# A change to a kernel

A Trainium2 kernel in raw Bass. Each change is traced through the code before it is run; then its result is given, and at the end why.

## The inputs

From the reference program:

~~~python
kernel_name = 'mk_seq_postln_d1_jaxref_r8_0adee2'
~~~

The reference program's inputs, by name, type and shape:

~~~text
L0_attn_x: float32 [4, 1024, 128]
L0_attn_Wq: float32 [128, 128]
L0_attn_Wk: float32 [128, 128]
L0_attn_Wv: float32 [128, 128]
L0_attn_Wo: float32 [128, 128]
L0_attn_Wg1: float32 [128, 8]
L0_attn_Wg2: float32 [8, 128]
L0_attn_ln_w: float32 [128]
L0_attn_ln_b: float32 [128]
L0_ffn_gate_w: float32 [128, 8]
L0_ffn_Wg: float32 [8, 128, 352]
L0_ffn_Wu: float32 [8, 128, 352]
L0_ffn_Wd: float32 [8, 352, 128]
L0_ffn_Sg: float32 [128, 176]
L0_ffn_Su: float32 [128, 176]
L0_ffn_Sd: float32 [176, 128]
~~~

## The kernel

This version passes the check below. Parts that the changes do not touch are left out, as marked.

~~~python
import math
from contextlib import ExitStack
import numpy as np
import concourse.bass as bass
from concourse import mybir
TOKENS, CH, HEADS, HD = 4096, 128, 16, 8
P = 128
H = P // 2
TILES = TOKENS // P
SEQ = 1024
BATCH_TILES = SEQ // P
EPS = 1e-5
U = 4
EXPERTS, TOP, INNER, SHARED = 8, 2, 352, 176
IC = 3
SC = 2
SLOTS = 2 * P
REGION = TOKENS + SLOTS
SLOT_TILES = (TOP * TOKENS + EXPERTS * (SLOTS - 1)) // SLOTS
DUMMY = SLOT_TILES - TOP * TOKENS // SLOTS
ROW = 132
DEST, WEIGHT = 128, 129
R = 4
QUADS = TILES // R
XR, KR, TR, VR, GR, SR = 4, 4, 3, 5, 3, 3
LAST_STEP = TILES + 5
SHARED_FROM = TILES + 1
SPLIT_FROM = 10
FINALS, FT = 8, TILES // 8
DEVIATION_CUTS = (0, 2, 4, 6, 7, 8)
DEVIATION_LAG = 1
FINALS_ON_ACT = 6
YROWS = TOP * TOKENS + (EXPERTS + DUMMY) * SLOTS
FAR_BELOW = -3.0e38
def constants():
    f = np.float32
    d = HD
    inv = (f(1.0) / np.power(f(10000.0), np.arange(0, d, 2, dtype=f) / f(d))).astype(f)
    ang = (np.arange(SEQ, dtype=f)[:, None] * inv[None, :]).astype(f).astype(np.float64)
    cos = np.concatenate([np.cos(ang), np.cos(ang)], -1)
    sin = np.concatenate([-np.sin(ang), np.sin(ang)], -1)
    tab = lambda a: np.tile(a.reshape(BATCH_TILES, P, d).transpose(1, 0, 2), (1, TOKENS // SEQ, 1)).reshape(P, TILES * d)
    row = np.arange(P)
    tri = (row[:, None] % H) <= np.arange(H)[None, :]
    own = (row[:, None] // HD) == (row[None, :] // HD)
    center = 0.5 * (np.eye(P) - 1.0 / P)
    parts = {"cos": tab(cos), "sin": tab(sin), "tri": tri, "own": own, "center": center, "identity": np.eye(P),
             "spread": (row[:, None] % 32) // HD == np.arange(4)[None, :],
             "countdown": np.tile(EXPERTS - np.arange(EXPERTS)[None, :], (P, 1)),
             "first": np.tile(np.arange(EXPERTS)[None, :] * REGION, (P, 1)),
             "row": np.arange(P)[:, None],
             "small": np.tile(np.array([[CH * EPS, EPS, -0.5]]), (P, 1))}
    at, n = {}, 0
    for k, a in parts.items():
        at[k] = (n, a.shape[1]); n += a.shape[1]
    return np.concatenate([np.asarray(a, f) for a in parts.values()], 1), at
def index_constants():
    p = np.arange(P)[:, None, None]
    pairs = (np.arange(TOP)[None, None, :] * TOKENS + np.arange(TILES)[None, :, None] * P + p).reshape(P, -1)
    return pairs.astype(np.int32)
def pad_rows():
    rows = np.zeros(((EXPERTS + DUMMY) * SLOTS, ROW), np.int32)
    rows[:, DEST] = TOP * TOKENS + np.arange(len(rows))
    return rows.view(np.float32)
def half_constants():
    r = np.arange(P)
    first = np.where(r[:, None] == 0, np.arange(EXPERTS)[None, :] * REGION, 0)
    return np.concatenate([r[:, None] < r[None, :], np.ones((P, P)), first], 1).astype(np.float16)
_, CONST_AT = constants()
CONST_W = sum(w for _, w in CONST_AT.values())
def build(nc, x, xT, Wqkv, Wg1T, Wg2, Wo, ln, gate_w, Wg, Wu, Wd, Sgu, Sd, consts, halves, indices, pads, out):
    f32, f16, i32, u32 = mybir.dt.float32, mybir.dt.float16, mybir.dt.int32, mybir.dt.uint32
    ALU, ACT, AX = mybir.AluOpType, mybir.ActivationFunctionType, mybir.AxisListType
    ctx = ExitStack()
    with ctx:
        sb = lambda n, s, d=f32: ctx.enter_context(nc.sbuf_tensor(n, s, d))
        ps = lambda n, s, d=f32: ctx.enter_context(nc.psum_tensor(n, s, d))
        sem = lambda n: ctx.enter_context(nc.semaphore(n))
        const_sb = sb("const_sb", [P, CONST_W])
        C = lambda k: const_sb[:, CONST_AT[k][0]:CONST_AT[k][0] + CONST_AT[k][1]]
# ... lines 81 to 98 left out
        x_sb = sb("x_sb", [P, TILES, P])
# ... lines 100 to 141 left out
        FFN_LOADS = 16 * (3 + 2 + IC)
# ... lines 143 to 166 left out
        y0 = x1_flat[:, 0:TILES * P].rearrange("p (t c) -> p t c", c=P)
        y1 = x1_flat[:, TILES * P:2 * TILES * P].rearrange("p (t c) -> p t c", c=P)
        final_parts = sb("final_parts", [P, TILES, 6])
        final_mean_var = sb("final_mean_var", [P, TILES, 2])
        final_var = sb("final_var", [P, TILES])
        final_inverse = sb("final_inverse", [P, TILES])
        final_shift = sb("final_shift", [P, TILES])
        rows = nc.dram_tensor("rows", [(EXPERTS + 1) * REGION, ROW], f32).ap()
        ydram = nc.dram_tensor("ydram", [YROWS, P], f32).ap()
        b_in = ps("b_in", [P, 512])
        b_turn = ps("b_turn", [P, 512])
        b_es = ps("b_es", [P, 4, 512])
        b_o = ps("b_o", [P, 512])
        b_p = ps("b_p", [P, 512])
        products_ps = b_es[:, 3, 256:512]
        outT = b_o[:, 0:P]
        gate_ps = b_turn[:, 2 * P:3 * P]
        projected_out = b_p[:, 0:2 * P]
        x1T_ps = b_p[:, 2 * P:3 * P]
        logits_ps = b_p[:, 3 * P:3 * P + R * EXPERTS]
        rank_ps = b_p[:, 3 * P + R * EXPERTS:3 * P + 2 * R * EXPERTS]
        ends_ps = b_p[:, 3 * P + 2 * R * EXPERTS:3 * P + (2 * R + 1) * EXPERTS]
        countdown_ps = b_p[:, 3 * P + (2 * R + 1) * EXPERTS:3 * P + (2 * R + 2) * EXPERTS]
        shared_up_banks = [b_es[:, n, :] for n in range(4)]
        shared_y = [b_in[:, :], b_turn[:, :]]
        slots_T_ps = b_in[:, 0:SLOTS]
        y_ps = b_p[:, 0:SLOTS]
        up_banks = [(b_es[:, 0, :], b_es[:, 1, :], b_es[:, 2, :]), (b_es[:, 3, :], b_turn[:, :], b_o[:, :])]
        weights_loaded = sem("weights_loaded")
        x_loaded = sem("x_loaded")
        indices_loaded = sem("indices_loaded")
        ffn_loaded = sem("ffn_loaded")
        warm_zeroed = sem("warm_zeroed")
        setup_act = sem("setup_act")
        setup_products = sem("setup_products")
        setup_dve = sem("setup_dve")
        setup_pool = sem("setup_pool")
        weights_padded = sem("weights_padded")
        weights_hi_done = sem("weights_hi_done")
        weights_lo_done = sem("weights_lo_done")
        projected = sem("projected")
        qk_silu_done = sem("qk_silu_done")
        v_done = sem("v_done")
# ... lines 210 to 245 left out
        table_loaded = sem("table_loaded")
        fill_rows_stored = sem("fill_rows_stored")
        dummy_rows_stored = sem("dummy_rows_stored")
        shared_gate_done = sem("shared_gate_done")
        shared_up_done = sem("shared_up_done")
        shared_silu_done = sem("shared_silu_done")
        shared_hidden_done = sem("shared_hidden_done")
        shared_y_done = sem("shared_y_done")
        shared_added = sem("shared_added")
        slots_turned = sem("slots_turned")
        slots_hi_done = sem("slots_hi_done")
        slots_copied = sem("slots_copied")
        meta_copied = sem("meta_copied")
        hidden_done = sem("hidden_done")
        expert_y_done = sem("expert_y_done")
        first_half_added = sem("first_half_added")
        first_added = sem("first_added")
        second_added = sem("second_added")
        final_stats = sem("final_stats")
        final_moments = sem("final_moments")
        final_var_eps = sem("final_var_eps")
        final_recip = sem("final_recip")
        final_rstd = sem("final_rstd")
        normalised = sem("normalised")
        last_normalised = sem("last_normalised")
        out_stored = sem("out_stored")
        xT_loaded = [sem(f"xT_loaded{k}") for k in range(XR)]
        expert_up_done = [sem(f"expert_up_done{c}") for c in range(IC)]
        expert_silu_done = [sem(f"expert_silu_done{c}") for c in range(IC)]
        energies_done = sem("energies_done")
        masked = [sem(f"masked{r}") for r in range(2)]
        slots_loaded = [sem(f"slots_loaded{k}") for k in range(U)]
        rows_scattered = [sem(f"rows_scattered{k}") for k in range(R)]
        yscaled = [sem(f"yscaled{k}") for k in range(U)]
        y_scattered = [sem(f"y_scattered{k}") for k in range(U)]
        results_loaded = [sem(f"results_loaded{k}") for k in range(FINALS)]
        block = ctx.enter_context(nc.Block())
        def tile(t):
            return 0 <= t < TILES
        def quad_routed(s):
            t = s - 5
            return t // R if tile(t) and t % R == R - 1 else None
        def rank_step(g):
            return R * g + R - 1 + 5 + (2 if g < QUADS - 1 else 1)
        def quad_ranked(s):
            return next((g for g in range(QUADS) if rank_step(g) == s), None)
        def quad_second(s):
            return quad_routed(s - 1) if quad_routed(s - 1) != QUADS - 1 and quad_routed(s) != QUADS - 1 else quad_routed(s)
        def slot_steps(eng, body, n, after, peel):
            for i in range(peel):
                for j in range(U):
                    body(i, j)
            with eng.Fori(peel, n // U) as i:
                for j in range(U):
                    body(i, j)
            for step in range(n // U * U, n + after):
                body(step // U, step % U)
        def exists(t, n=SLOT_TILES):
            return not isinstance(t, int) or 0 <= t < n
        def stage(i, j, lag):
            k = j + lag
            return exists(U * i + k), U * i + k, k % U, i + k // U
        @block.sync
        def _(sp):
# ... lines 310 to 316 left out
            for b in range(4):
                sp.dma_start(x_sb[:, 8 * b:8 * b + 8, :], x[SEQ * b:SEQ * (b + 1), :].rearrange("(t p) c -> p t c", p=P)).then_inc(x_loaded, 16)
            sp.dma_start(rows[EXPERTS * REGION:EXPERTS * REGION + DUMMY * SLOTS, :], pads[EXPERTS * SLOTS:, :]).then_inc(dummy_rows_stored, 16)
            w_down_chunks = w_down[:, :, :].rearrange("p e (c h) -> p e c h", c=IC)
# ... lines 321 to 349 left out
            def load(i, j):
                t = U * i + j
                at = sp.value_load(tile_list[0:1, bass.ds(2 * t, 1)], min_val=0, max_val=EXPERTS * REGION + (DUMMY - 1) * SLOTS)
                at = sp.snap(at)
                if exists(t - U):
                    sp.wait_ge(slots_turned, t - U + 1)
                    sp.wait_ge(meta_copied, t - U + 1)
                    sp.wait_ge(table_loaded, 16)
                sp.dma_start(slot_rows[:, j, :, :], rows[bass.ds(at, SLOTS), :].rearrange("(b p) w -> p b w", p=P)).then_inc(slots_loaded[j], 16)
            slot_steps(sp, load, SLOT_TILES, 0, 2)
            for k in range(U):
                sp.wait_ge(y_scattered[k], 32 * ((SLOT_TILES - k + U - 1) // U))
            for q in range(FINALS):
                for c, dst in enumerate((y0, y1)):
                    sp.dma_start(dst[:, FT * q:FT * q + FT, :], ydram[c * TOKENS + q * FT * P:c * TOKENS + (q + 1) * FT * P, :]
                                 .rearrange("(t p) c -> p t c", p=P)).then_inc(results_loaded[q], 16)
            for q in range(FINALS):
                if q < FINALS_ON_ACT:
                    sp.wait_ge(normalised, FT * (q + 1))
                else:
                    sp.wait_ge(last_normalised, FT * (q - FINALS_ON_ACT + 1))
                sp.dma_start(out[q * FT * P:(q + 1) * FT * P, :].rearrange("(t p) c -> p t c", p=P), x_sb[:, FT * q:FT * q + FT, :]).then_inc(out_stored, 16)
            sp.wait_ge(out_stored, 16 * FINALS)
        @block.tensor
        def _(pe):
            pe.wait_ge(weights_loaded, 128)
            def proj(t):
                if not tile(t):
                    return
                pe.wait_ge(xT_loaded[t % XR], 16 * (t // XR + 1))
                if tile(t - 1):
                    pe.wait_ge(v_done, t)
                x_t = xT_ring[:, t % XR, :]
                nc.tensor.matmul(b_in[:, 0:3 * P], x_t, w_raw[:, :], start=True, stop=True)
                for c in range(2):
                    for h in range(2):
# ... lines 386 to 389 left out
            def turn(t):
                if not tile(t):
                    return
                pe.wait_ge(roped_done, t + 1)
                if tile(t - 1):
                    pe.wait_ge(turns_copied, t); pe.wait_ge(gate_tanh_done, t)
                nc.tensor.matmul(gate_ps, w_gate[:, :], xT_ring[:, t % XR, :], start=True, stop=True)
                nc.tensor.transpose(b_turn[:, 0:P], roped[:, t % KR, P:2 * P], C("identity"))
                nc.tensor.transpose(b_turn[:, P:2 * P], roped[:, t % KR, 0:P], C("identity")).then_inc(turned, 1)
            def energies(t):
                if not tile(t):
# ... lines 401 to 412 left out
            def products_of(t):
                if not tile(t):
                    return
                pe.wait_ge(v_done, t + 1)
                if tile(t - 1):
                    pe.wait_ge(products_masked, t)
                k = t % KR
                nc.tensor.matmul(products_ps, roped[:, k, P:2 * P], v_rows[:, k, :, :].rearrange("p a n -> p (a n)"), start=True, stop=True).then_inc(products_done, 1)
            def attend(t):
                if not tile(t):
# ... lines 423 to 481 left out
                    last = nc.tensor.transpose(x1T_ps, x1_rows[:, s - 4, 0, 0:P], C("identity"))
# ... lines 483 to 486 left out
            def shared_up(q):
                for c in range(SC):
                    if q:
                        pe.wait_ge(shared_hidden_done, 2 * q - 1 + c)
                    for gu in range(2):
# ... lines 492 to 495 left out
                        nc.tensor.matmul(bank, w, xl, start=False, stop=False)
                        nc.tensor.matmul(bank, wlo, xh, start=False, stop=True).then_inc(shared_up_done if gu else shared_gate_done, 1)
            def shared_down(q):
                k = q % 2
                pe.wait_ge(shared_hidden_done, 2 * q + 2)
                if q >= 2:
                    pe.wait_ge(shared_added, q - 1)
                for n in range(4):
                    o = shared_y[k][:, n * P:(n + 1) * P]
                    nc.tensor.matmul(o, shared_hidden_T[:, k, 0, n * P:(n + 1) * P], shared_w_down[:, 0, :], start=True, stop=False)
                    mm = nc.tensor.matmul(o, shared_hidden_T[0:SHARED - P, k, 1, n * P:(n + 1) * P], shared_w_down[0:SHARED - P, 1, :], start=False, stop=True)
                mm.then_inc(shared_y_done, 1)
# ... lines 508 to 522 left out
            nc.tensor.matmul(b_p[:, P:2 * P], g1T[:, :], g2[:, :], start=True, stop=True)
            nc.tensor.matmul(b_p[:, 2 * P:3 * P], ln_b_cols[:, :], wo[:, :], start=True, stop=True).then_inc(setup_products, 1)
            proj(1)
            pe.wait_ge(setup_act, 4)
# ... lines 527 to 543 left out
            def slot_turn(i, j, lag):
                ok, t, k, r = stage(i, j, lag)
                if not ok:
                    return
                pe.wait_ge(slots_loaded[k], 16 * (r + 1))
                if exists(t - 1):
                    pe.wait_ge(slots_copied, t)
                for b in range(2):
                    mm = nc.tensor.transpose(slots_T_ps[:, b * P:(b + 1) * P], slot_rows[:, k, b, 0:P], C("identity"))
                mm.then_inc(slots_turned, 1)
            def expert_of(t):
                return pe.value_load(tile_list[0:1, bass.ds(2 * t + 1, 1)], min_val=0, max_val=EXPERTS - 1)
            def up(i, j, e):
                t = U * i + j
                pe.wait_ge(slots_copied, t + 1)
                for c in range(IC):
                    for gu in range(2):
# ... lines 561 to 567 left out
            def down(i, j, lag, e):
                ok, t, k, r = stage(i, j, lag)
                if not ok:
                    return
                pe.wait_ge(hidden_done, t + 1)
                if exists(t - 1):
                    pe.wait_ge(yscaled[(j + lag - 1) % U], i + (j + lag - 1) // U + 1)
                for b in range(2):
                    for c in range(IC):
                        n = min(P, INNER - c * P)
                        mm = nc.tensor.matmul(y_ps[:, b * P:(b + 1) * P], hidden_T[0:n, k % 2, c, b * P:(b + 1) * P],
                                              w_down_flat[0:n, bass.ds(e * (IC * P) + c * P, P)], start=(c == 0), stop=(c == IC - 1))
                mm.then_inc(expert_y_done, 1)
            slot_turn(0, 0, 0)
            owner = [None] * U
            def experts(i, j):
                t = U * i + j
                last_owner = owner[j - 1] if j else (expert_of(t - 1) if exists(t - 1) else None)
                if exists(t):
                    owner[j] = expert_of(t)
                    up(i, j, owner[j])
                slot_turn(i, j, 1)
                down(i, j, -1, last_owner)
            slot_steps(pe, experts, SLOT_TILES, 1, 2)
        @block.scalar
        def _(act):
            act.dma_start(g1T[:, :], Wg1T).then_inc(weights_loaded, 16)
            act.dma_start(g2[:, :], Wg2).then_inc(weights_loaded, 16)
            act.dma_start(half[:, :], halves).then_inc(weights_loaded, 16)
            act.dma_start(router_w[:, :], gate_w).then_inc(weights_loaded, 16)
            act.wait_ge(warm_zeroed, 1)
            nc.scalar.activation(squares_out[:, 0:1], silu_warm[:, :], ACT.Silu)
            act.wait_ge(weights_loaded, 128)
            nc.scalar.activation(rhs2[:, 0:P], C("center"), ACT.Copy).then_inc(setup_act, 1)
            def silu_qk(t):
                act.wait_ge(projected, t + 1)
                if tile(t - KR):
                    act.wait_ge(cos_done, t - KR + 1); act.wait_ge(sin_done, t - KR + 1)
                nc.scalar.activation(qk[:, t % KR, :], b_in[:, 0:2 * P], ACT.Silu).then_inc(qk_silu_done, 1)
            def v_copy(t):
                if tile(t - KR):
# ... lines 609 to 617 left out
            def turns_copy(t):
# ... lines 619 to 623 left out
                for j in range(4):
                    nc.scalar.activation(turns[:, t % TR, j * P:(j + 1) * P], b_turn[:, P:2 * P], ACT.Copy, scale=C("spread")[:, j:j + 1])
                nc.scalar.activation(turns[:, t % TR, 4 * P:6 * P], b_turn[:, 0:2 * P], ACT.Copy).then_inc(turns_copied, 1)
                if tile(t - GR):
                    act.wait_ge(gated, t - GR + 1)
                nc.scalar.activation(gate_tanh[:, t % GR, :], gate_ps, ACT.Tanh, scale=0.5).then_inc(gate_tanh_done, 1)
            def x1T_hi(t):
                if not tile(t):
                    return
                nc.scalar.activation(x1T[:, 0, t * P:(t + 1) * P], x1T_ps, ACT.Copy).then_inc(x1T_hi_done, 1)
            def squares(t):
                if not tile(t):
                    return
                if tile(t - 1):
                    act.wait_ge(squares_summed, t)
                if tile(t - 2):
                    act.wait_ge(var_eps_done, t - 1)
                nc.scalar.activation(squares_out[:, :], projected_out[:, 0:P], ACT.Square, accum_out=stat[:, t % 2, 0:1]).then_inc(squares_summed, 1)
            def normalise(t):
                if not tile(t):
                    return
                act.wait_ge(x1_shift_done, t + 1)
                both = x_plus[:, t % 2, :].unsqueeze(1).broadcast_to([P, TOP, P])
                nc.scalar.activation(x1_rows[:, t, :, 0:P], both, ACT.Identity, scale=rstd[:, 1 - t % 2, 1:2], bias=x1_shift[:, t % 2:t % 2 + 1]).then_inc(x1_done, 1)
            def weigh(g):
                act.wait_ge(gap_done, g + 1)
                nc.scalar.activation(gap_tanh[:, :], gap[:, g % 2, :], ACT.Tanh, scale=0.5).then_inc(gap_tanh_done, 1)
                act.wait_ge(gap_tanh_done, g + 1)
                for c in range(TOP):
                    ins = nc.scalar.activation(x1_rows[:, R * g:R * g + R, c, WEIGHT:WEIGHT + 1], gap_tanh[:, :].unsqueeze(2), ACT.Copy,
                                               scale=(0.5, -0.5)[c], bias=0.5)
                ins.then_inc(weighed, 1)
            def split(e):
                if e < 0:
                    act.wait_ge(ffn_loaded, FFN_LOADS)
                    nc.scalar.activation(shared_hi[:, :, 0:SHARED], shared_staged[:, :, :], ACT.Copy).then_inc(weights_hi_done, 1)
                else:
                    nc.scalar.activation(w_hi[:, e, :, 0:INNER], ffn_staged[:, e, :, :], ACT.Copy).then_inc(weights_hi_done, 1)
            def shared(q):
                for c in range(SC):
                    act.wait_ge(shared_gate_done, 2 * q + c + 1)
                    if q >= 2:
                        act.wait_ge(shared_hidden_done, 2 * (q - 2) + c + 1)
                    elif q == 0 and c == 0:
                        act.wait_ge(attended, TILES)
                    nc.scalar.activation(shared_silu_T[:, q % 2, c, :], shared_up_banks[c], ACT.Silu).then_inc(shared_silu_done, 1)
            act.wait_ge(setup_pool, 4)
            silu_qk(0); v_copy(0)
            act.wait_ge(setup_products, 1)
            nc.scalar.activation(w_gate[:, :], b_p[:, P:2 * P], ACT.Copy).then_inc(setup_act, 1)
            nc.scalar.activation(rhs2[:, P:], b_p[:, 0:P], ACT.Copy, scale=math.sqrt(CH)).then_inc(setup_act, 1)
            nc.scalar.activation(bias_row[:, :], b_p[:, 2 * P:3 * P], ACT.Copy).then_inc(setup_act, 1)
            silu_qk(1); v_copy(1)
            turns_copy(0)
# ... lines 678 to 700 left out
            def slots_hi(i, j, lag):
                ok, t, k, r = stage(i, j, lag)
                if not ok:
                    return
                act.wait_ge(slots_turned, t + 1)
                nc.scalar.activation(slots_T[:, k % 2, 0, :], slots_T_ps, ACT.Copy).then_inc(slots_hi_done, 1)
            def silu(i, j, c):
                t = U * i + j
                if exists(t - 2) and c == 0:
                    act.wait_ge(hidden_done, t - 1)
                act.wait_ge(expert_up_done[c], t + 1)
                nc.scalar.activation(silu_gate[:, j % 2, c, :], up_banks[j % 2][c][:, 0:SLOTS], ACT.Silu).then_inc(expert_silu_done[c], 1)
            def scale(i, j, lag):
                ok, t, k, r = stage(i, j, lag)
                if not ok:
                    return
                act.wait_ge(expert_y_done, t + 1); act.wait_ge(meta_copied, t + 1)
                if exists(t - U):
                    act.wait_ge(y_scattered[k], 32 * r)
                for b in range(2):
                    ins = nc.scalar.activation(scaled_y[:, k, b, :], y_ps[:, b * P:(b + 1) * P], ACT.Copy, scale=slot_meta[:, k, b, 1:2])
                ins.then_inc(yscaled[k], 1)
            slots_hi(0, 0, 0)
            def experts(i, j):
                if exists(U * i + j):
                    for c in range(IC):
                        silu(i, j, c)
                slots_hi(i, j, 1)
                scale(i, j, -1)
            slot_steps(act, experts, SLOT_TILES, 1, 2)
            for q in range(FINALS_ON_ACT):
                act.wait_ge(final_rstd, 1 + sum(p <= q for p in DEVIATION_CUTS[1:]))
                for t in range(FT * q, FT * q + FT):
                    nc.scalar.activation(x_sb[:, t, :], x_sb[:, t, :], ACT.Identity, scale=final_inverse[:, t:t + 1],
                                         bias=final_shift[:, t:t + 1]).then_inc(normalised, 1)
        @block.vector
        def _(dve):
            dve.wait_ge(weights_loaded, 128)
            nc.vector.tensor_scalar(wo_scaled[:, :], wo[:, :], ln_w_b[:, 0:1], None, ALU.mult).then_inc(setup_dve, 1)
            nc.vector.memset(ones[:, :], 1.0).then_inc(setup_dve, 1)
            dve.wait_ge(setup_dve, 2)
            nc.vector.tensor_scalar(ln_b_cols[:, :], ones[:, :], ln_w_b[:, 1:2], None, ALU.mult).then_inc(setup_dve, 1)
            def rope_cos(t):
                if not tile(t):
                    return
                dve.wait_ge(qk_silu_done, t + 1)
                if tile(t - KR):
                    dve.wait_ge(turned, t - KR + 1)
                    dve.wait_ge(products_done, t - KR + 1)
                cos = const_sb[:, CONST_AT["cos"][0] + t * HD:CONST_AT["cos"][0] + (t + 1) * HD].unsqueeze(1).broadcast_to([P, 2 * HEADS, HD])
                nc.vector.tensor_tensor(roped[:, t % KR, :].rearrange("p (h d) -> p h d", d=HD),
                                        qk[:, t % KR, :].rearrange("p (h d) -> p h d", d=HD), cos, ALU.mult).then_inc(cos_done, 1)
            def rope_add(t):
                if not tile(t):
                    return
                dve.wait_ge(cos_done, t + 1); dve.wait_ge(sin_done, t + 1)
                nc.vector.tensor_tensor(roped[:, t % KR, :], roped[:, t % KR, :], turned_qk[:, t % 2, :], ALU.add).then_inc(roped_done, 1)
            def mask(t, r):
                if not tile(t):
                    return
                dve.wait_ge(products_done if r else energies_done, t + 1)
                if tile(t - 2):
                    dve.wait_ge(attended, t - 1)
                tri = C("tri").unsqueeze(1).unsqueeze(1).broadcast_to([P, 2, 4, H])
                nc.vector.tensor_tensor(masked_energies[:, t % 2, 2 * r:2 * r + 2, :].rearrange("p c (b n) -> p c b n", n=H),
                                        b_es[:, 2 * r:2 * r + 2, 0:256].rearrange("p c (b n) -> p c b n", n=H), tri, ALU.mult).then_inc(masked[r], 1)
            def mask_products(t):
                if not tile(t):
                    return
                dve.wait_ge(products_done, t + 1)
                if tile(t - 2):
                    dve.wait_ge(attended, t - 1); dve.wait_ge(state_added, t - 1 - (t - 1) // BATCH_TILES)
                nc.vector.tensor_tensor(products[:, t % 2, :, :], products_ps.rearrange("p (a n) -> p a n", a=2),
                                        C("own").unsqueeze(1).broadcast_to([P, 2, P]), ALU.mult).then_inc(products_masked, 1)
            def gate(t):
                if not tile(t):
                    return
                dve.wait_ge(attended, t + 1); dve.wait_ge(gate_tanh_done, t + 1)
                if tile(t - 2):
                    dve.wait_ge(bank_p_written, t - 1)
                nc.vector.scalar_tensor_tensor(out=gated_out[:, t % 2, :], in0=gate_tanh[:, t % GR, :], scalar=1.0, in1=outT,
                                               op0=ALU.add, op1=ALU.mult).then_inc(gated, 1)
            def add_x(t):
                if not tile(t):
# ... lines 785 to 790 left out
                nc.vector.scalar_tensor_tensor(out=x_plus[:, t % 2, :], in0=projected_out[:, P:2 * P], scalar=rstd[:, t % 2, 0:1], in1=x_sb[:, t, :],
                                               op0=ALU.mult, op1=ALU.add).then_inc(x_summed, 1)
            def x1_shifted(t):
                if not tile(t):
                    return
                dve.wait_ge(powers_done, t + 2); dve.wait_ge(x1_moments, t + 1)
                nc.vector.scalar_tensor_tensor(out=x1_shift[:, t % 2:t % 2 + 1], in0=stat[:, 1 - t % 2, 1:2], scalar=-1.0, in1=rstd[:, 1 - t % 2, 1:2],
                                               op0=ALU.mult, op1=ALU.mult).then_inc(x1_shift_done, 1)
            def x_stats(t):
                if not tile(t):
                    return
                dve.wait_ge(x_summed, t + 1)
                nc.vector.bn_stats(moment_parts[:, t % 2, :], x_plus[:, t % 2, :]).then_inc(x1_stats, 1)
            def x_moments(t):
                if not tile(t):
                    return
                dve.wait_ge(x1_stats, t + 1)
                nc.vector.bn_aggr(stat[:, 1 - t % 2, 1:3], moment_parts[:, t % 2, :]).then_inc(x1_moments, 1)
            def x1T_lo(t):
                if not tile(t):
                    return
                dve.wait_ge(x1T_hi_done, t + 1)
                nc.vector.tensor_tensor(x1T[:, 1, t * P:(t + 1) * P], x1T_ps, x1T[:, 0, t * P:(t + 1) * P], ALU.subtract).then_inc(x1T_lo_done, 1)
            link = [0]
            def route(ins):
                link[0] += 1
                ins.then_inc(route_step, 1)
                dve.wait_ge(route_step, link[0])
# ... lines 819 to 821 left out
            def choose_first(g):
                dve.wait_ge(bank_p_written, R * g + R - 1 + 5 - 1)
                route(nc.vector.tensor_reduce(top_logits[:, 0, :], logits, AX.X, ALU.max))
                route(nc.vector.tensor_tensor(is_top[:, :, :], logits, wide(top_logits[:, 0, :]), ALU.is_equal))
                route(nc.vector.tensor_tensor(is_top[:, :, :], is_top[:, :, :], countdown, ALU.mult))
                route(nc.vector.tensor_reduce(top_score[:, :], is_top[:, :, :], AX.X, ALU.max))
                route(nc.vector.tensor_tensor(one_hot[:, g % 2, 0, :, :], countdown, wide(top_score[:, :]), ALU.is_equal))
                nc.vector.scalar_tensor_tensor(out=rest_logits[:, :, :], in0=one_hot[:, g % 2, 0, :, :], scalar=FAR_BELOW, in1=logits,
                                               op0=ALU.mult, op1=ALU.add).then_inc(logits_read, 1)
            def choose_second(g):
                dve.wait_ge(logits_read, g + 1)
                route(nc.vector.tensor_reduce(top_logits[:, 1, :], rest_logits[:, :, :], AX.X, ALU.max))
                route(nc.vector.tensor_tensor(is_top[:, :, :], rest_logits[:, :, :], wide(top_logits[:, 1, :]), ALU.is_equal))
                route(nc.vector.tensor_tensor(is_top[:, :, :], is_top[:, :, :], countdown, ALU.mult))
                route(nc.vector.tensor_reduce(top_score[:, :], is_top[:, :, :], AX.X, ALU.max))
                route(nc.vector.tensor_tensor(one_hot[:, g % 2, 1, :, :], countdown, wide(top_score[:, :]), ALU.is_equal))
# ... lines 838 to 846 left out
            def locate(g):
                dve.wait_ge(bank_p_written, rank_step(g) - 1)
                nc.vector.tensor_tensor(picked_places[:, :, :, :], one_hot[:, g % 2, :, :, :],
                                        rank_ps.rearrange("p (t e) -> p t e", e=EXPERTS).unsqueeze(1).broadcast_to([P, TOP, R, EXPERTS]),
                                        ALU.mult).then_inc(rank_read, 1)
                dve.wait_ge(rank_read, g + 1)
                with nc.allow_low_precision("whole numbers below 2^24, exact in either type"):
                    nc.vector.tensor_reduce(place[:, g, :, :], picked_places[:, :, :, :], AX.X, ALU.add).then_inc(placed, 1)
            def shared_add(q):
                dve.wait_ge(shared_y_done, q + 1)
                nc.vector.tensor_tensor(x_sb[:, R * q:R * q + R, :], shared_y[q % 2].rearrange("p (t c) -> p t c", t=R), x1_rows[:, R * q:R * q + R, 0, 0:P],
                                        ALU.add).then_inc(shared_added, 1)
            def shared(q):
                if q == 0:
                    dve.wait_ge(attended, TILES); dve.wait_ge(x1_done, TILES - 1)
                for c in range(SC if q < QUADS else 0):
# ... lines 863 to 865 left out
                    nc.vector.tensor_tensor(shared_hidden_T[:, q % 2, c, :], shared_silu_T[:, q % 2, c, :],
                                            shared_up_banks[2 + c], ALU.mult).then_inc(shared_hidden_done, 1)
                if q:
                    shared_add(q - 1)
            table_link = [0]
            def table():
                def chain(ins):
                    table_link[0] += 1
                    ins.then_inc(table_step, 1)
                    dve.wait_ge(table_step, table_link[0])
# ... lines 876 to 903 left out
            dve.wait_ge(setup_dve, 4); dve.wait_ge(countdown_set, 1)
            nc.vector.tensor_tensor(router_w_lo[:, :], router_w[:, :], router_w_hi[:, :], ALU.subtract).then_inc(setup_dve, 1)
            nc.vector.memset(chosen[:, :, :, :], 0.0).then_inc(setup_dve, 1)
            nc.vector.memset(w_hi_rows[:, :, INNER:], 0.0).then_inc(weights_padded, 1)
# ... lines 908 to 940 left out
            def evac(i, j, lag):
                ok, t, k, r = stage(i, j, lag)
                if not ok:
                    return
                dve.wait_ge(slots_hi_done, t + 1)
                nc.vector.tensor_tensor(slots_T[:, k % 2, 1, :], slots_T_ps, slots_T[:, k % 2, 0, :], ALU.subtract).then_inc(slots_copied, 1)
                if exists(t - U):
                    dve.wait_ge(y_scattered[k], 32 * r)
                    dve.wait_ge(yscaled[k], r)
                nc.vector.tensor_copy(slot_meta[:, k, :, :].bitcast(i32), slot_rows[:, k, :, DEST:DEST + 2].bitcast(i32)).then_inc(meta_copied, 1)
            def hidden(i, j, c):
                t = U * i + j
                dve.wait_ge(expert_silu_done[c], t + 1)
                if c == 0 and exists(t - 2):
                    dve.wait_ge(expert_y_done, t - 1)
                ins = nc.vector.tensor_tensor(hidden_T[:, j % 2, c, :], silu_gate[:, j % 2, c, :], up_banks[j % 2][c][:, SLOTS:], ALU.mult)
                if c == IC - 1:
                    ins.then_inc(hidden_done, 1)
            evac(0, 0, 0)
            def experts(i, j):
                for c in range(IC):
                    hidden(i, j, c)
                evac(i, j, 1)
            slot_steps(dve, experts, SLOT_TILES, 0, 2)
            def final_scale(n):
                cols = slice(FT * DEVIATION_CUTS[n], FT * DEVIATION_CUTS[n + 1])
                dve.wait_ge(final_recip, n + 1)
                if DEVIATION_CUTS[n] >= FINALS_ON_ACT:
                    for t in range(FT * DEVIATION_CUTS[n], FT * DEVIATION_CUTS[n + 1]):
                        nc.vector.tensor_scalar(x_sb[:, t, :], x_sb[:, t, :], final_mean_var[:, t, 0:1], final_inverse[:, t:t + 1],
                                                ALU.subtract, ALU.mult).then_inc(last_normalised, 1)
                    return
                nc.vector.scalar_tensor_tensor(out=final_shift[:, cols], in0=final_mean_var[:, cols, 0], scalar=-1.0, in1=final_inverse[:, cols],
                                               op0=ALU.mult, op1=ALU.mult).then_inc(final_rstd, 1)
            for q in range(FINALS):
                a, b = FT * q, FT * (q + 1)
                if q:
                    dve.wait_ge(first_added, q)
                else:
                    dve.wait_ge(results_loaded[0], 32)
                    nc.vector.tensor_tensor(x_sb[:, a:b, :], x_sb[:, a:b, :], y0[:, a:b, :], ALU.add).then_inc(first_half_added, 1)
                    dve.wait_ge(first_half_added, 1)
                nc.vector.tensor_tensor(x_sb[:, a:b, :], x_sb[:, a:b, :], y1[:, a:b, :], ALU.add).then_inc(second_added, 1)
                dve.wait_ge(second_added, q + 1)
                for t in range(a, b):
                    nc.vector.bn_stats(final_parts[:, t, :], x_sb[:, t, :]).then_inc(final_stats, 1)
                for t in range(a, b):
                    dve.wait_ge(final_stats, t + 1)
                    nc.vector.bn_aggr(final_mean_var[:, t, :], final_parts[:, t, :]).then_inc(final_moments, 1)
                if q in DEVIATION_CUTS[1:]:
                    final_scale(DEVIATION_CUTS.index(q) - 1)
            final_scale(len(DEVIATION_CUTS) - 2)
        @block.gpsimd
        def _(pool):
            nc.gpsimd.memset(silu_warm[:, :], 0.0).then_inc(warm_zeroed, 1)
            nc.gpsimd.memset(v_spread[:, :, :, :, :], 0.0).then_inc(setup_pool, 1)
            nc.gpsimd.memset(v_rows[:, :, 1, :], 0.0).then_inc(setup_pool, 1)
            nc.gpsimd.memset(stat[:, :, :], 1.0).then_inc(setup_pool, 1)
            nc.gpsimd.memset(x1_rows[:, :, :, P:], 0.0).then_inc(setup_pool, 1)
            pool.wait_ge(weights_loaded, 128)
            def rope_sin(t):
                if not tile(t):
                    return
                pool.wait_ge(qk_silu_done, t + 1)
                if tile(t - 2):
                    pool.wait_ge(roped_done, t - 1)
                sin = const_sb[:, CONST_AT["sin"][0] + t * HD:CONST_AT["sin"][0] + (t + 1) * HD].rearrange("p (s d) -> p s d", s=2)
                sin = sin.unsqueeze(1).broadcast_to([P, 2 * HEADS, 2, HD // 2])
                swapped = bass.AP(qk, offset=(t % KR) * 2 * P + HD // 2, ap=[[KR * 2 * P, P], [HD, 2 * HEADS], [-(HD // 2), 2], [1, HD // 2]])
                nc.gpsimd.tensor_tensor(turned_qk[:, t % 2, :].rearrange("p (h s d) -> p h s d", s=2, d=HD // 2), swapped, sin, ALU.mult).then_inc(sin_done, 1)
            def add_state(t):
                if not tile(t) or (t + 1) % BATCH_TILES == 0:
                    return
                pool.wait_ge(products_masked, t + 1)
                if tile(t + 1 - SR):
                    pool.wait_ge(attended, t + 2 - SR)
                to = states[:, (t + 1) % SR, :]
                if t % BATCH_TILES == 0:
                    nc.gpsimd.tensor_copy(to, products[:, t % 2, 0, :]).then_inc(state_added, 1)
                else:
                    pool.wait_ge(state_added, t - t // BATCH_TILES)
                    nc.gpsimd.tensor_tensor(to, states[:, t % SR, :], products[:, t % 2, 0, :], ALU.add).then_inc(state_added, 1)
            def powers(s):
                if not (tile(s - 2) or tile(s - 3)):
                    return
                if tile(s - 2):
                    pool.wait_ge(squares_summed, s - 1)
                if tile(s - 3):
                    pool.wait_ge(x1_moments, s - 2)
                if tile(s - 5):
                    pool.wait_ge(x1_done, s - 4)
                small = C("small")
                nc.gpsimd.tensor_tensor(var_eps[:, :], bass.AP(stat, offset=3 * (s % 2), ap=[[6, P], [2, 2]]), small[:, 0:2], ALU.add).then_inc(var_eps_done, 1)
                pool.wait_ge(var_eps_done, s - 1)
                nc.gpsimd.tensor_tensor(rstd[:, s % 2, :], var_eps[:, :], small[:, 2:3].broadcast_to([P, 2]), ALU.pow).then_inc(powers_done, 1)
            def scatter(t, c):
                if t % R == 0 and c == 0:
                    pool.wait_ge(placed, t // R + 1); pool.wait_ge(weighed, t // R + 1); pool.wait_ge(destinations_set, 1)
                nc.gpsimd.indirect_dma_start(out=rows, out_offset=bass.IndirectOffsetOnAxis(ap=place[:, t // R, c, t % R:t % R + 1], axis=0),
                                             in_=x1_rows[:, t, c, :], in_offset=None).then_inc(rows_scattered[t % R], 16)
            def bias(g):
                if g == 0:
                    pool.wait_ge(x_loaded, 64); pool.wait_ge(setup_act, 4)
                xq = x_sb[:, R * g:R * g + R, :]
                nc.gpsimd.tensor_tensor(xq, xq, bias_row[:, :].unsqueeze(1).broadcast_to([P, R, P]), ALU.add).then_inc(x_biased, 1)
            def split(e):
                pool.wait_ge(weights_hi_done, e + 2)
                if e < 0:
                    nc.gpsimd.tensor_tensor(shared_lo[:, :, 0:SHARED], shared_staged[:, :, :], shared_hi[:, :, 0:SHARED], ALU.subtract).then_inc(weights_lo_done, 1)
                else:
                    nc.gpsimd.tensor_tensor(w_lo[:, e, :, 0:INNER], ffn_staged[:, e, :, :], w_hi[:, e, :, 0:INNER], ALU.subtract).then_inc(weights_lo_done, 1)
            for t in range(3):
                rope_sin(t)
# ... lines 1054 to 1066 left out
                    split((s - SPLIT_FROM) // 2 - 1)
                if quad_ranked(s) is not None:
                    ready += range(R * quad_ranked(s), R * quad_ranked(s) + R)
            for t in ready:
                scatter(t, 0); scatter(t, 1)
            def scatter_results(j, n):
                pool.wait_ge(table_made, 1); pool.wait_ge(yscaled[j], n)
                for b in range(2):
                    nc.gpsimd.indirect_dma_start(out=ydram, out_offset=bass.IndirectOffsetOnAxis(ap=slot_meta[:, j, b, 0:1].bitcast(u32), axis=0),
                                                 in_=scaled_y[:, j, b, :], in_offset=None).then_inc(y_scattered[j], 16)
            with pool.Fori(1, SLOT_TILES // U + 1) as n:
                for j in range(U):
                    scatter_results(j, n)
            for j in range(SLOT_TILES % U):
                scatter_results(j, SLOT_TILES // U + 1)
            def inverse_deviation(n):
                cols, small = slice(FT * DEVIATION_CUTS[n], FT * DEVIATION_CUTS[n + 1]), C("small")
                width = FT * (DEVIATION_CUTS[n + 1] - DEVIATION_CUTS[n])
                pool.wait_ge(final_moments, FT * DEVIATION_CUTS[n + 1])
                nc.gpsimd.tensor_tensor(final_var[:, cols], final_mean_var[:, cols, 1],
                                        small[:, 1:2].broadcast_to([P, width]), ALU.add).then_inc(final_var_eps, 1)
                pool.wait_ge(final_var_eps, n + 1)
                nc.gpsimd.tensor_tensor(final_inverse[:, cols], final_var[:, cols], small[:, 2:3].broadcast_to([P, width]), ALU.pow).then_inc(final_recip, 1)
            for q in range(1, FINALS):
                a, b = FT * q, FT * (q + 1)
                pool.wait_ge(results_loaded[q], 32)
                nc.gpsimd.tensor_tensor(x_sb[:, a:b, :], x_sb[:, a:b, :], y0[:, a:b, :], ALU.add).then_inc(first_added, 1)
                if q - DEVIATION_LAG in DEVIATION_CUTS[1:]:
                    inverse_deviation(DEVIATION_CUTS.index(q - DEVIATION_LAG) - 1)
            for n in range(len(DEVIATION_CUTS) - 1):
                if DEVIATION_CUTS[n + 1] + DEVIATION_LAG >= FINALS:
                    inverse_deviation(n)
def kernel(**inputs):
    import numpy as _np
    import concourse.bacc as _bacc
    from concourse import mybir as _mybir
    from concourse.bass_utils import run_bass_kernel_spmd as _run
    a = lambda n: _np.asarray(inputs["L0_attn_" + n])
    f = lambda n: _np.asarray(inputs["L0_ffn_" + n])
    x = a("x").reshape(TOKENS, CH)
    data = dict(
        x=x, xT=x.T, Wqkv=_np.concatenate([a("Wq"), a("Wk"), a("Wv")], 1), Wg1T=a("Wg1").T, Wg2=a("Wg2"), Wo=a("Wo"),
        ln=_np.stack([a("ln_w"), a("ln_b")], 1), gate_w=f("gate_w"), Wg=f("Wg"), Wu=f("Wu"), Wd=f("Wd"),
        Sgu=_np.stack([f("Sg"), f("Su")], 1), Sd=f("Sd"),
        consts=constants()[0], halves=half_constants(), indices=index_constants(), pads=pad_rows())
    nc = _bacc.Bacc("TRN2", target_bir_lowering=False, num_devices=1)
    arrays, args = {}, {}
    for name, array in data.items():
        array = _np.ascontiguousarray(array)
        arrays["in_" + name] = array
        args[name] = nc.dram_tensor("in_" + name, array.shape, _mybir.dt.from_np(array.dtype), kind="ExternalInput").ap()
    out = nc.dram_tensor("out_0", (TOKENS, CH), _mybir.dt.float32, kind="ExternalOutput").ap()
    build(nc, out=out, **args)
    r = _run(nc, [arrays], core_ids=[0])
    return _np.asarray(r.results[0]["out_0"]).reshape(4, SEQ, CH)
~~~

## The check

Each version is built for the chip and then run in the instruction-level simulator with its race detector on. The run must end, and the outputs must be finite and agree with the reference within bounds. A version can fail by a data race, a semaphore race, a deadlock, NaN or inf, wrong values, a read of memory that it has not written, or a refusal by the build. The simulator fills memory that was never written with NaN and refuses most reads of bytes that still belong to an earlier tile.

## Change 1, to the kernel above

~~~diff
--- before.py
+++ after.py
@@ -27,9 +27,7 @@
 SHARED_FROM = TILES + 1
 SPLIT_FROM = 10
 FINALS, FT = 8, TILES // 8
-DEVIATION_CUTS = (0, 2, 4, 6, 7, 8)
-DEVIATION_LAG = 1
-FINALS_ON_ACT = 6
+ACT_FINALS = (3, 3, 3, 3, 3, 3, 3, 2)
 YROWS = TOP * TOKENS + (EXPERTS + DUMMY) * SLOTS
 FAR_BELOW = -3.0e38
 def constants():
@@ -191,6 +189,7 @@
         shared_y = [b_in[:, :], b_turn[:, :]]
         slots_T_ps = b_in[:, 0:SLOTS]
         y_ps = b_p[:, 0:SLOTS]
+        sum_banks = [b_in[:, :], b_es[:, 3, :], b_turn[:, :], b_o[:, :], b_es[:, 0, :], b_es[:, 1, :], b_es[:, 2, :], b_p[:, :]]
         up_banks = [(b_es[:, 0, :], b_es[:, 1, :], b_es[:, 2, :]), (b_es[:, 3, :], b_turn[:, :], b_o[:, :])]
         weights_loaded = sem("weights_loaded")
         x_loaded = sem("x_loaded")
@@ -258,9 +257,7 @@
         meta_copied = sem("meta_copied")
         hidden_done = sem("hidden_done")
         expert_y_done = sem("expert_y_done")
-        first_half_added = sem("first_half_added")
-        first_added = sem("first_added")
-        second_added = sem("second_added")
+        results_summed = sem("results_summed")
         final_stats = sem("final_stats")
         final_moments = sem("final_moments")
         final_var_eps = sem("final_var_eps")
@@ -364,10 +361,8 @@
                     sp.dma_start(dst[:, FT * q:FT * q + FT, :], ydram[c * TOKENS + q * FT * P:c * TOKENS + (q + 1) * FT * P, :]
                                  .rearrange("(t p) c -> p t c", p=P)).then_inc(results_loaded[q], 16)
             for q in range(FINALS):
-                if q < FINALS_ON_ACT:
-                    sp.wait_ge(normalised, FT * (q + 1))
-                else:
-                    sp.wait_ge(last_normalised, FT * (q - FINALS_ON_ACT + 1))
+                on_act = sum(ACT_FINALS[:q + 1])
+                sp.wait_ge(normalised, on_act); sp.wait_ge(last_normalised, FT * (q + 1) - on_act)
                 sp.dma_start(out[q * FT * P:(q + 1) * FT * P, :].rearrange("(t p) c -> p t c", p=P), x_sb[:, FT * q:FT * q + FT, :]).then_inc(out_stored, 16)
             sp.wait_ge(out_stored, 16 * FINALS)
         @block.tensor
@@ -589,6 +584,17 @@
                 slot_turn(i, j, 1)
                 down(i, j, -1, last_owner)
             slot_steps(pe, experts, SLOT_TILES, 1, 2)
+            def group(a, q):
+                return a[:, FT * q:FT * q + FT, :].rearrange("p t c -> p (t c)")
+            pe.wait_ge(slots_copied, SLOT_TILES)
+            for q in range(FINALS):
+                if q == FINALS - 1:
+                    pe.wait_ge(yscaled[(SLOT_TILES - 1) % U], (SLOT_TILES - 1) // U + 1)
+                nc.tensor.matmul(sum_banks[q], C("identity"), group(x_sb, q), start=True, stop=False, skip_group_check=True)
+            for q in range(FINALS):
+                pe.wait_ge(results_loaded[q], 32)
+                nc.tensor.matmul(sum_banks[q], C("identity"), group(y0, q), start=False, stop=False, skip_group_check=True)
+                nc.tensor.matmul(sum_banks[q], C("identity"), group(y1, q), start=False, stop=True, skip_group_check=True).then_inc(results_summed, 1)
         @block.scalar
         def _(act):
             act.dma_start(g1T[:, :], Wg1T).then_inc(weights_loaded, 16)
@@ -728,10 +734,11 @@
                 slots_hi(i, j, 1)
                 scale(i, j, -1)
             slot_steps(act, experts, SLOT_TILES, 1, 2)
-            for q in range(FINALS_ON_ACT):
-                act.wait_ge(final_rstd, 1 + sum(p <= q for p in DEVIATION_CUTS[1:]))
-                for t in range(FT * q, FT * q + FT):
-                    nc.scalar.activation(x_sb[:, t, :], x_sb[:, t, :], ACT.Identity, scale=final_inverse[:, t:t + 1],
+            for q in range(FINALS):
+                act.wait_ge(final_rstd, q + 1)
+                for n in range(ACT_FINALS[q]):
+                    t = FT * q + n
+                    nc.scalar.activation(x_sb[:, t, :], sum_banks[q][:, n * P:(n + 1) * P], ACT.Identity, scale=final_inverse[:, t:t + 1],
                                          bias=final_shift[:, t:t + 1]).then_inc(normalised, 1)
         @block.vector
         def _(dve):
@@ -962,34 +969,25 @@
                     hidden(i, j, c)
                 evac(i, j, 1)
             slot_steps(dve, experts, SLOT_TILES, 0, 2)
-            def final_scale(n):
-                cols = slice(FT * DEVIATION_CUTS[n], FT * DEVIATION_CUTS[n + 1])
-                dve.wait_ge(final_recip, n + 1)
-                if DEVIATION_CUTS[n] >= FINALS_ON_ACT:
-                    for t in range(FT * DEVIATION_CUTS[n], FT * DEVIATION_CUTS[n + 1]):
-                        nc.vector.tensor_scalar(x_sb[:, t, :], x_sb[:, t, :], final_mean_var[:, t, 0:1], final_inverse[:, t:t + 1],
-                                                ALU.subtract, ALU.mult).then_inc(last_normalised, 1)
-                    return
+            def final_scale(q):
+                cols = slice(FT * q, FT * q + FT)
+                dve.wait_ge(final_recip, q + 1)
                 nc.vector.scalar_tensor_tensor(out=final_shift[:, cols], in0=final_mean_var[:, cols, 0], scalar=-1.0, in1=final_inverse[:, cols],
                                                op0=ALU.mult, op1=ALU.mult).then_inc(final_rstd, 1)
+                for n in range(ACT_FINALS[q], FT):
+                    t = FT * q + n
+                    nc.vector.tensor_scalar(x_sb[:, t, :], sum_banks[q][:, n * P:(n + 1) * P], final_mean_var[:, t, 0:1], final_inverse[:, t:t + 1],
+                                            ALU.subtract, ALU.mult).then_inc(last_normalised, 1)
             for q in range(FINALS):
-                a, b = FT * q, FT * (q + 1)
-                if q:
-                    dve.wait_ge(first_added, q)
-                else:
-                    dve.wait_ge(results_loaded[0], 32)
-                    nc.vector.tensor_tensor(x_sb[:, a:b, :], x_sb[:, a:b, :], y0[:, a:b, :], ALU.add).then_inc(first_half_added, 1)
-                    dve.wait_ge(first_half_added, 1)
-                nc.vector.tensor_tensor(x_sb[:, a:b, :], x_sb[:, a:b, :], y1[:, a:b, :], ALU.add).then_inc(second_added, 1)
-                dve.wait_ge(second_added, q + 1)
-                for t in range(a, b):
-                    nc.vector.bn_stats(final_parts[:, t, :], x_sb[:, t, :]).then_inc(final_stats, 1)
-                for t in range(a, b):
+                dve.wait_ge(results_summed, q + 1)
+                for n in range(FT):
+                    nc.vector.bn_stats(final_parts[:, FT * q + n, :], sum_banks[q][:, n * P:(n + 1) * P]).then_inc(final_stats, 1)
+                for t in range(FT * q, FT * q + FT):
                     dve.wait_ge(final_stats, t + 1)
                     nc.vector.bn_aggr(final_mean_var[:, t, :], final_parts[:, t, :]).then_inc(final_moments, 1)
-                if q in DEVIATION_CUTS[1:]:
-                    final_scale(DEVIATION_CUTS.index(q) - 1)
-            final_scale(len(DEVIATION_CUTS) - 2)
+                if q:
+                    final_scale(q - 1)
+            final_scale(FINALS - 1)
         @block.gpsimd
         def _(pool):
             nc.gpsimd.memset(silu_warm[:, :], 0.0).then_inc(warm_zeroed, 1)
@@ -1079,23 +1077,14 @@
                     scatter_results(j, n)
             for j in range(SLOT_TILES % U):
                 scatter_results(j, SLOT_TILES // U + 1)
-            def inverse_deviation(n):
-                cols, small = slice(FT * DEVIATION_CUTS[n], FT * DEVIATION_CUTS[n + 1]), C("small")
-                width = FT * (DEVIATION_CUTS[n + 1] - DEVIATION_CUTS[n])
-                pool.wait_ge(final_moments, FT * DEVIATION_CUTS[n + 1])
+            small = C("small")
+            for q in range(FINALS):
+                cols = slice(FT * q, FT * q + FT)
+                pool.wait_ge(final_moments, FT * (q + 1))
                 nc.gpsimd.tensor_tensor(final_var[:, cols], final_mean_var[:, cols, 1],
-                                        small[:, 1:2].broadcast_to([P, width]), ALU.add).then_inc(final_var_eps, 1)
-                pool.wait_ge(final_var_eps, n + 1)
-                nc.gpsimd.tensor_tensor(final_inverse[:, cols], final_var[:, cols], small[:, 2:3].broadcast_to([P, width]), ALU.pow).then_inc(final_recip, 1)
-            for q in range(1, FINALS):
-                a, b = FT * q, FT * (q + 1)
-                pool.wait_ge(results_loaded[q], 32)
-                nc.gpsimd.tensor_tensor(x_sb[:, a:b, :], x_sb[:, a:b, :], y0[:, a:b, :], ALU.add).then_inc(first_added, 1)
-                if q - DEVIATION_LAG in DEVIATION_CUTS[1:]:
-                    inverse_deviation(DEVIATION_CUTS.index(q - DEVIATION_LAG) - 1)
-            for n in range(len(DEVIATION_CUTS) - 1):
-                if DEVIATION_CUTS[n + 1] + DEVIATION_LAG >= FINALS:
-                    inverse_deviation(n)
+                                        small[:, 1:2].broadcast_to([P, FT]), ALU.add).then_inc(final_var_eps, 1)
+                pool.wait_ge(final_var_eps, q + 1)
+                nc.gpsimd.tensor_tensor(final_inverse[:, cols], final_var[:, cols], small[:, 2:3].broadcast_to([P, FT]), ALU.pow).then_inc(final_recip, 1)
 def kernel(**inputs):
     import numpy as _np
     import concourse.bacc as _bacc
~~~

### Trace

1. The hunks in order.
- Constants: `DEVIATION_CUTS`, `DEVIATION_LAG` and `FINALS_ON_ACT` go; `ACT_FINALS = (3,3,3,3,3,3,3,2)` comes.
- `sum_banks`: eight PSUM views, each [128, 512] fp32: `b_in`, `b_es[:,3]`, `b_turn`, `b_o`, `b_es[:,0..2]`, `b_p`.
- Semaphores: `first_half_added`, `first_added` and `second_added` go; `results_summed` comes.
- SP: the store of group q waits on both `normalised` and `last_normalised`.
- PE: 8 identity matmuls of `x_sb`, then 16 of `y0` and `y1`, into `sum_banks[q]`.
- ACT: normalises tiles n < `ACT_FINALS[q]` from `sum_banks[q]` into `x_sb`.
- DVE: the adds go; `bn_stats` reads PSUM; `final_scale(q)` normalises the remaining tiles from `sum_banks[q]`.
- Pool: the `y0` adds go; one variance and power pair per group.

2. Shapes and operands. `FT = 32 // 8 = 4`, so `group(a, q)` is [128, 512] fp32, contiguous, and its output fills exactly one 2 KiB bank. `C("identity")` is [128, 128] fp32 in SBUF, and identity transposed times the group is the group. The operands are SBUF and the output PSUM. The `tensor_scalar` has one tensor input from PSUM and two fp32 pointer scalars in SBUF. Pool touches only SBUF. The ACT and DVE outputs go to SBUF. No PSUM is added: 1+1+4+1+1 = 8 banks as before.

3. Accumulation. Do eight open groups clear each other's bits? Each `start=True` matmul writes all 128 partitions of its own bank, and the eight entries are eight different banks. The `y0` and `y1` matmuls with `start=False` find every bit set and add. No other matmul follows on PE, so each bank ends with x + y0 + y1.

4. Overwriting banks at the end of the expert loop. `SLOT_TILES = (8192 + 8*255) // 256 = 39`, so t runs 0 to 38.
- `b_in` holds `slots_T_ps`. `pe.wait_ge(slots_copied, 39)` follows the last DVE subtract, which waited `slots_hi_done` 39 for the ACT copy. Both readers are covered.
- `up_banks`: `down` for t = 38 waits `hidden_done` 39. That increment sits on the c = 2 multiply of t = 38, the last of its kind on DVE, and each multiply waited `expert_silu_done[c]` for ACT. Tile 38 uses `b_es[:,0..2]`, tile 37 uses `b_es[:,3]`, `b_turn` and `b_o`, whose `hidden_done` 38 was waited a step earlier. One increment for three multiplies is the form the loop already uses; the new matmuls come after the same wait on PE.
- `b_p` holds `y_ps`. Tile 38 has k = 2, r = 9, so `yscaled[2]` ends at 10. The new wait is `yscaled[38 % 4]` at `38 // 4 + 1 = 10`, placed before q = 7, the only `b_p` write. The counts agree.

5. PE reads `x_sb`. Its last writer is DVE `shared_add`. No new wait names `shared_added`, but `shared_add` precedes `evac` and `hidden` in the DVE program, and PE has waited `slots_copied` 39. The calls to `shared` are left out, so the order of the last `shared_add` cannot be checked further from the printed lines. `y0` and `y1` group q are loaded by two DMAs onto `results_loaded[q]`; `pe.wait_ge(results_loaded[q], 32)` is the full count of that semaphore, so both have landed.

6. Writes into `x_sb` after the PE read. ACT waits `final_rstd` q+1, which follows `final_recip`, `final_moments` and `results_summed` q+1. The Trainium skill, "TensorE: Matmul & The Clock Gate", states that matmuls start and end in program order, so the `x_sb` matmul for group q is finished when `results_summed` reaches q+1. ACT and DVE write different tiles: for q = 0, ACT tiles 0 to 2 and DVE tile 3; for q = 7, ACT 28 and 29, DVE 30 and 31.

7. Counts and progress. `results_summed` reaches 8. `final_stats` and `final_moments` reach 32. Pool waits 4, 8, ..., 32 and raises `final_recip` to 8. DVE runs `final_scale(q - 1)` after the moments of group q; it waits `final_recip` q, which needs `final_moments` 4q, already issued. `final_scale(7)` waits 8, which needs 32. SP waits: q = 0 gives `normalised` 3 and `last_normalised` 1; q = 3 gives 12 and 4; q = 7 gives 23 and 32 − 23 = 9. ACT makes 7·3 + 2 = 23 increments and DVE 7·1 + 2 = 9. Each semaphore has one incrementing engine. No wait is unreachable and no cycle forms.

8. Small tensors. Pool writes `final_var` and `final_inverse` at disjoint columns per q, with `final_var_eps` between the pair. DVE reads `final_mean_var` columns of group q after `final_recip` q+1, which follows `final_moments`. ACT reads `final_shift` after `final_rstd`. These reads all have a semaphore behind them.

9. Who is in bank q at the same time? `bn_stats` on `sum_banks[q]` follows `results_summed` q+1, and PE never returns to that bank; later matmuls go to other banks. ACT's reads follow `final_rstd` q+1, which lies after `final_stats` of the group. The remaining pair is inside `final_scale(q)`. The increment `.then_inc(final_rstd, 1)` is on the `scalar_tensor_tensor`, which stands before the loop `for n in range(ACT_FINALS[q], FT)`. For q = 0:
- DVE raises `final_rstd` to 1 and goes on, with no wait, to `tensor_scalar` reading `b_in[:, 384:512]`.
- ACT passes `act.wait_ge(final_rstd, 1)` and reads `b_in[:, 0:128]`, `[128:256]`, `[256:384]`.

Does anything order them? ACT has no wait on `last_normalised`, DVE has none on `normalised`; only SP waits on those. ACT's next wait, `final_rstd` 2, comes after its three reads. Both engines read all 128 partitions of one bank, released by the same event. For q = 3 the bank is `b_o`; for q = 7 it is `b_p`, with ACT on columns 0:256 and DVE on 256:512.

10. Is a read against a read at different columns harmless? The Trainium skill, "PSUM — Partial Sum Buffer", states that any two of TensorE, ScalarE and VectorE in one bank and quadrant at once raise a collision error, that a ScalarE read with a VectorE read counts, that disjoint columns do not help, and that colliding readers mostly get wrong data. In the earlier version these normalising reads came from `x_sb` in SBUF; the change moves both into the bank. This is an unordered pair of accesses to one PSUM bank.

11. Weighing. Shapes, accumulation flags, bank hand-over from the expert loop and all counts close. The missing order in step 9 exists in the program on every schedule, in all eight groups, first at q = 0 in `b_in`. The open point of step 5 would be a data race as well and rests on unprinted lines. The doubt is whether the detector reports a read with a read in one bank; the Trainium skill does not say. The forecast is a PSUM bank conflict between ACT's `activation` and DVE's `tensor_scalar` on `sum_banks[0]`.

Verdict before the run: it fails with a data race (chance of passing: 30 in 100).

### Result

The version failed with a data race.

~~~text
PsumBankConflict: PSUM bank conflict (core 0): Activation READ(b_in) and the earlier DVE READ(b_in) both use PSUM bank 0, partitions 0-31, and nothing orders them: the earlier instruction is DVE instruction #750 and engine Activation is only synchronized with DVE instructions through #749.
Prior Instruction I-7677 : DVE TensorScalarPtr out=[dt.float32@x_sb_set+384:[[4096, 128], [1, 128]]] in=[dt.float32@b_in_set+384:[[512, 128], [1, 128]], dt.float32@final_mean_var_set+6:[[64, 128], [1, 1]], dt.float32@final_inverse_set+3:[[32, 128], [1, 1]]] op0=AluOpType.subtract reverse0=False op1=AluOpType.mult reverse1=False apply_transpose=False is_tensor_scalar_addr=False is_scalar_tensor_tensor=False is_tensor_tensor_scan=False negate_second_output=False  update:S[last_normalised]++1
Current Instruction I-5927 : ACT Activation wait:S[final_rstd]>=1 out=[dt.float32@x_sb_set:[[4096, 128], [1, 128]]] in=[dt.float32@b_in_set:[[512, 128], [1, 128]], dt.float32@final_shift_set:[[32, 128], [1, 1]], dt.float32@final_inverse_set:[[32, 128], [1, 1]], 0] func=ActivationFunctionType.Identity  update:S[normalised]++1
~~~

## Trying a fix

Step 9 found it. In `b_in`, bank 0, DVE #750 (I-7677, columns 384:512, raising `last_normalised`) follows #749, the last DVE instruction ACT I-5927 is synchronized with through `final_rstd`. ACT must wait for each group's `last_normalised` count; DVE never returns to that bank afterwards.

~~~diff
--- before.py
+++ after.py
@@ -737,4 +737,5 @@
             for q in range(FINALS):
                 act.wait_ge(final_rstd, q + 1)
+                act.wait_ge(last_normalised, FT * (q + 1) - sum(ACT_FINALS[:q + 1]))
                 for n in range(ACT_FINALS[q]):
                     t = FT * q + n
~~~

ACT now waits for `last_normalised` 1, 2, 3, 4, 5, 6, 7 and 9, so every DVE read of bank q has ended before ACT reads it. DVE makes exactly those increments and waits for nothing from this ACT loop, so no cycle forms. The next `bn_stats` uses another bank. What remains is a fault the first one hid: the last `x_sb` writer rests on unprinted calls, and the identity matmuls could miss the value bounds. Chance of passing: 88 in 100.

The patched version passed the check.

The pass confirms that holding ACT until DVE's `tensor_scalar` reads of the same group are done clears the conflict in all eight groups, with reachable counts; it was not run on a chip. The patch cures the fault and keeps the split by `ACT_FINALS`. It gives up only the overlap of the two engines within one bank, while DVE may work on the next group's bank. Moving the `final_rstd` increment, with its `scalar_tensor_tensor`, behind the group's last `tensor_scalar` is another place, untested.

## Why change 1 failed

The rule is in the Trainium skill, "PSUM — Partial Sum Buffer": two engines must not access one bank and quadrant at once, reads against reads and disjoint columns included. Before the change both engines normalised from `x_sb` in SBUF, where that rule does not apply. On a chip the failing version would be expected to end with an error status, and likely with wrong values, whenever the reads overlap (not run).

The trace in hindsight. The forecast was right. Steps 9 and 10 decided it and hold: step 9 found the unordered pair and step 10 supplied the rule. The result settles the doubt of step 11: the detector does report a read against a read in one bank. Step 5 rested on left-out lines for the order of the last `shared_add`; the patched version adds no wait on `shared_added` and passes, which shows only that the detector found no race there.

To carry over. When a change moves an operand from SBUF into PSUM and two engines share the work by columns, list every engine that touches each bank and quadrant, reads included. Check that any two accesses there by different engines are ordered: where one engine releases the other, the increment must come with or after the completion of its last access before the hand-over.
